# A change to a kernel

A Trainium2 kernel in raw Bass. Each change is traced through the code before it is run; then its result is given, and at the end why.

## The inputs

From the reference program:

~~~python
kernel_name = 'mk_adaln_attn_ffn_d1_seqx_r4_b85a25'
~~~

The reference program's inputs, by name, type and shape:

~~~text
x: float32 [64, 64, 512]
itok_B_1_198: int32 [64]
itok_B_0_6: int32 [64]
L0_cond_weights: float32 [200, 64, 64]
L0_attn_Wq: float32 [512, 512]
L0_attn_bq: float32 [512]
L0_attn_Wk: float32 [512, 256]
L0_attn_bk: float32 [256]
L0_attn_Wv: float32 [512, 256]
L0_attn_bv: float32 [256]
L0_attn_Wo: float32 [512, 512]
L0_attn_bo: float32 [512]
L0_attn_Wr: float32 [512, 16]
L0_attn_br: float32 [16]
L0_cond2_W: float32 [512, 512]
L0_cond2_A: float32 [8, 16, 512]
L0_cond2_Bm: float32 [8, 512, 16]
L0_cond2_scalings: float32 [8]
L0_ffn_gate_W_packed: int32 [4096, 256]
L0_ffn_gate_scales: float32 [4096, 16]
L0_ffn_up_W_packed: int32 [4096, 256]
L0_ffn_up_scales: float32 [4096, 16]
L0_ffn_down_W_packed: int32 [512, 2048]
L0_ffn_down_scales: float32 [512, 128]
~~~

## The kernel

This version passes the check below. Parts that the changes do not touch are left out, as marked.

~~~python
from contextlib import ExitStack
import numpy as np
import concourse.bass as bass
from concourse import mybir
F32 = mybir.dt.float32
F32R = mybir.dt.float32r
I32 = mybir.dt.int32
U32 = mybir.dt.uint32
BF16 = mybir.dt.bfloat16
ALU = mybir.AluOpType
ACT = mybir.ActivationFunctionType
AX_X = mybir.AxisListType.X
# ... lines 13 to 16 left out
TOK = 256
# ... lines 18 to 24 left out
HI, LO = 0, 1
THREE = [(HI, HI), (HI, LO), (LO, HI)]
def build(nc, a, out):
    B, C, D = a["x"].shape
    NCP = a["gate_packed"].shape[0]
    KC = D // P
    NB = TOK // C
    NP = NB // 2
    NT = B // NB
# ... lines 34 to 39 left out
    HALF = TILE // 2
    TOPK = C // 2
    MIXES = 4
    assert D == TILE and C == 64 and KC == 4 and NS == 4 and NQ == 4 and NF == 8 and NG == 8 and NCP == 16 and NT == 2 * NF
# ... lines 44 to 49 left out
    x_v = a["x"].rearrange("(t q b) c d -> t (b c) q d", q=NP, b=2)
    x1_v = out.rearrange("(t q b) c d -> t (b c) q d", q=NP, b=2)
    out_tiles = out.rearrange("(t e q b) c d -> t (b c) (e q) d", e=2, q=2, b=2)
    cond_rows = a["cond_weights"].rearrange("s c d -> (s c) d")
    with ExitStack() as ctx:
        def sem(name):
            return ctx.enter_context(nc.semaphore(name))
# ... lines 57 to 68 left out
        with ExitStack() as token_stage:
            sb = sb_in(token_stage)
            ps = ps_in(token_stage)
            wq = sb("wq", [P, 2, KC, 512], F32R)
            wk = sb("wk", [P, 2, KC, 256], F32R)
            wv = sb("wv", [P, 2, KC, 256], F32R)
            k_diagonal = sb("k_diagonal", [P, 2, NB, 2, 4, C], F32R)
            x_in = sb("x_in", [P, 2, NP, D], F32)
            wo = sb("wo", [P, 2, KC, 512], F32R)
            with ExitStack() as staging:
                w_stage = sb_in(staging)("w_stage", [P, 2, KC, 512], F32)
                wa_stage = sb_in(staging)("wa_stage", [P, KC, P], F32)
                wb_stage = sb_in(staging)("wb_stage", [P, D], F32)
                batch_rows_f = sb_in(staging)("batch_rows_f", [2 * NB, NB, P], F32)
            probs = sb("probs", [P, NP, KV_HEADS, 2, C], F32)
            probsT = sb("probsT", [P, KV_HEADS, P], F32)
            attnT = sb("attnT", [P, 2, KC, P], F32R)
            x1T = sb("x1T", [P, 2, KC, TOK], F32R)
            hs = sb("hs", [P, 2, KC, TOK], F32R)
            q_parts = sb("q_parts", [P, 2, 2, NB, 2, C], F32R)
            w2 = sb("w2", [P, 2, KC, 512], F32R)
            wr = sb("wr", [P, 2, KC, HEADS], F32R)
            wa = sb("wa", [P, 2, KC, P], F32R)
# ... lines 92 to 107 left out
            mix = sb("mix", [P, MIXES, NP, C], F32)
            mix_tile = sb("mix_tile", [P, 2, NP, 2, C], F32)
            x1 = sb("x1", [P, NP, D], F32)
# ... lines 111 to 115 left out
            rope_in = sb("rope_in", [P, 2, 2, TOK], F32)
            rope_sin = sb("rope_sin", [P, 2, TOK], F32)
            v_sb = sb("v_sb", [P, NP, KV_HEADS, HD], F32)
            row_max = sb("row_max", [P, NP, 2, KV_HEADS], F32)
            row_sum = sb("row_sum", [P, NP, 2, KV_HEADS], F32)
            row_inv = sb("row_inv", [P, NP, 2, KV_HEADS], F32)
            xa = sb("xa", [P, TOK], F32)
            z_sb = xa[0:HEADS, :]
            k_whole = sb("k_whole", [P, 2, TOK], F32R)
            xa_parts = sb("xa_parts", [P, 2, TOK], F32R)
            h_mats = sb("h_mats", [P, 2, NM + 1, P], F32)
            h_out = sb("h_out", [P, NM, 2, P], F32R)
            proj = [ps(f"proj{i}", [P, 512], F32) for i in range(2)]
            scores = [ps(f"scores{q}", [P, 2, KV_HEADS, C], F32) for q in range(NP)]
# ... lines 130 to 135 stand in the diff
            gu_slot = [sb(f"gu_slot{j}", [P, NM, 2, 256], F32R) for j in range(2)]
            first_tile = sb("h_in0", [P, NM, 2, 2, HALF], F32R)
            gu_slot += [sb(f"gu_slot{j}", [P, NM, 2, 256], F32R) for j in range(2, NS)]
            copy_p1 = sb("copy_p1", [P, HALF], F32)
            copy_p6 = sb("copy_p6", [P, HALF], F32)
            copy_p5 = sb("copy_p5", [P, HALF], F32)
            gate_val = sb("gate_val", [P, 2, 2, HALF], F32)
            up_val = sb("up_val", [P, 2, HALF], F32)
# ... lines 144 to 156 left out
        cond_row_ready = sem("cond_row_ready")
        mix_ld = [sem(f"mix_ld{n}") for n in range(MIXES)]
        raw_ld = [sem(f"raw_ld{n}") for n in range(4)]
        raw_hi, raw_lo = sem("raw_hi"), sem("raw_lo")
        mix_cleared, mix_ready = sem("mix_cleared"), sem("mix_ready")
        scores_full, pv_step = sem("scores_full"), sem("pv_step")
        x_ld = [sem("x_ld0"), sem("x_ld1")]
# ... lines 164 to 169 stand in the diff
        k_cleared, k_hi, k_lo, k_ready = sem("k_cleared"), sem("k_hi"), sem("k_lo"), sem("k_ready")
        q_hi, q_ready = sem("q_hi"), [sem("q_ready0"), sem("q_ready1")]
        scores_max, scores_used = sem("scores_max"), sem("scores_used")
        exp_done, sum_step, probs_ready = sem("exp_done"), sem("sum_step"), sem("probs_ready")
        pT_full, pT_used = sem("pT_full"), sem("pT_used")
        pv_full, pv_hi, pv_used = sem("pv_full"), sem("pv_hi"), sem("pv_used")
        turn_full, turn_hi, turn_used = sem("turn_full"), sem("turn_hi"), sem("turn_used")
# ... lines 177 to 191 left out
        acc_stored = [sem("acc_stored0"), sem("acc_stored1")]
        p1_full, p2_full, p6_full, p7_full = sem("p1_full"), sem("p2_full"), sem("p6_full"), sem("p7_full")
        p5_full, p3_full, p4_full = sem("p5_full"), sem("p3_full"), sem("p4_full")
        p1_copied, p6_copied, p5_copied = sem("p1_copied"), sem("p6_copied"), sem("p5_copied")
        gate_first, gate_second, up_first, up_second = sem("gate_first"), sem("gate_second"), sem("up_first"), sem("up_second")
        down_done, down_full, acc_added = sem("down_done"), sem("down_full"), sem("acc_added")
        sq_done, gin_done, tanh_done, gval_done = sem("sq_done"), sem("gin_done"), sem("tanh_done"), sem("gval_done")
# ... lines 199 to 206 stand in the diff
        PRIMED = 1
        AHEAD, BEHIND = "ahead", "behind"
        def uses_before(it, name):
            bank = BANK[name]
            def count(names):
                return sum(BANK[x] == bank for x in names)
            if isinstance(it, str) and it == AHEAD:
                return count(HEAD[:HEAD.index(name)])
            before = USES[:USES.index(name)]
            if isinstance(it, int) and it == 0:
                return count(HEAD) + count([x for x in before if x not in TAIL])
            start = count(HEAD) - count(TAIL)
            if isinstance(it, str) and it == BEHIND:
                return start + (NT - 1) * count(USES) + count(TAIL) + count(BODY) + count(TAIL[:TAIL.index(name)])
            if isinstance(it, int) and it == NT - 1:
                return start + it * count(USES) + count([x for x in before if x not in HEAD])
            return start + it * count(USES) + count(before)
        def full_wait(eng, it, name):
            eng.wait_ge(proj_full[BANK[name]], uses_before(it, name) + 1)
            return proj[BANK[name]]
        def evacuated(eng, it, name):
            eng.wait_ge(proj_free[BANK[name]], uses_before(it, name) + 1 + PRIMED)
# ... lines 229 to 235 left out
        def raw_views(j):
            _, parts, cols, n = RAW[j]
            if cols is None:
                return stages[n][:], parts[:, HI, :], parts[:, LO, :]
            return stages[n][:, :, 0:cols], parts[:, HI], parts[:, LO]
        EARLY = 3
        SLOTS = [2 if t < 2 else 1 for t in range(NT)]
        UNITS = [[divmod(u, 6) for u in range(sum(SLOTS[:t]), sum(SLOTS[:t + 1]))] for t in range(NT)]
# ... lines 244 to 248 left out
        DQ = 8
# ... lines 250 to 259 left out
        def _(sp):
            sp.sem_inc(x1_stored, PRIMED)
# ... lines 262 to 284 left out
            def route(it, t):
                evacuated(sp, it, "z")
# ... lines 287 to 302 left out
            def iteration(t):
# ... lines 304 to 315 left out
                evacuated(sp, t, "o0")
                passed()
                evacuated(sp, t, "o1")
# ... lines 319 to 334 left out
            route(AHEAD, 0)
# ... lines 336 to 340 left out
            evacuated(sp, NT - 2, "q3")
            weights_stored(1)
            load_gate_up(0, 0)
            sp.wait_ge(scores_full, NT * NP)
# ... lines 345 to 353 left out
            evacuated(sp, BEHIND, "h3")
# ... lines 355 to 360 left out
            sp.wait_ge(x1_stored, NT * 16 + PRIMED)
# ... lines 362 to 431 left out
        def _(pool):
# ... lines 433 to 448 left out
            def gather(t):
                if t >= MIXES:
                    pool.wait_ge(mix_ready, (t - MIXES + 1) * 2)
                for q in range(NP):
                    pair = t * NP + q
# ... lines 454 to 459 left out
            def split_store(c, n, step, src, parts, dst, order="p n u h -> p n u h"):
# ... lines 461 to 466 left out
                pool.tensor_copy(parts[:, :, HI, :], src).then_inc(w_step, 1)
                pool.wait_ge(w_step, step + 1)
                pool.tensor_tensor(parts[:, :, LO, :], src, parts[:, :, HI, :].bitcast(F32), ALU.subtract).then_inc(w_step, 1)
# ... lines 470 to 475 left out
            def scale_unit(c, k, last=False):
                row = ROW[k]
                s0 = c * WSTEPS + WSTEP[k]
                pool.wait_ge(dq_step, c * 6 * DQ + (k + 1) * DQ)
                pool.tensor_tensor(lut_v[:, row], lut_v[:, row], signed_scale[:].bitcast(F32), ALU.mult).then_inc(w_step, 1)
                if k < 3:
                    load_packed(c, k + 3)
                elif not last:
                    load_packed(c + 1, k - 3)
            def store_unit(c, k):
# ... lines 486 to 500 left out
                combine(s0 + 2, s2, s1, a11, ALU.subtract)
                split_store(c, n0 + 1, s0 + 3, lut_v[:, THIRD_ROW], w_parts[:, 1], w_scr[c, chunk, :, W_S1:W_S2 + 1])
                combine(s0 + 5, a21, a11, a21, ALU.subtract)
                split_store(c, n0 + 2, s0 + 6, lut_v[:, UP_ROW], w_parts[:, 0], w_scr[c, chunk, :, W_S3:W_A22 + 1])
                combine(s0 + 8, a12, a12, s2, ALU.subtract)
                split_store(c, n0 + 3, s0 + 9, lut_v[:, GATE_ROW, 1:2], w_parts[:, 1, 0:1], w_scr[c, chunk, :, W_S4:W_S4 + 1])
            def k_low(t):
                pool.wait_ge(k_hi, t + 1)
                pool.tensor_tensor(rope_in[:, 0], rope_in[:, 0], k_whole[:].bitcast(F32), ALU.subtract).then_inc(k_lo, 1)
            def q_low(t):
                pool.wait_ge(q_hi, t * 2 + 1)
                pool.tensor_tensor(q_parts[:, LO, 0].rearrange("p b r c -> p r b c"), rope_in[:, 1].rearrange("p r (b c) -> p r b c", c=C),
                                   q_parts[:, HI, 0].rearrange("p b r c -> p r b c").bitcast(F32), ALU.subtract).then_inc(q_ready[0], 1)
            def spread(it, t, c):
                s0 = (t * 2 + c) * 4
                m = h_mats[:, c]
                evacuated(pool, it, f"h{2 * c}")
                passed()
                evacuated(pool, it, f"h{2 * c + 1}")
                passed()
                pool.tensor_tensor(m[:, H_T1], m[:, H_B12], m[:, H_B11], ALU.subtract).then_inc(h_combined, 1)
                pool.tensor_tensor(m[:, H_T3], m[:, H_B22], m[:, H_B12], ALU.subtract).then_inc(h_combined, 1)
                pool.wait_ge(h_combined, s0 + 1)
                pool.tensor_tensor(m[:, H_T2], m[:, H_B22], m[:, H_T1], ALU.subtract).then_inc(h_combined, 1)
                pool.wait_ge(h_combined, s0 + 3)
                pool.tensor_tensor(m[:, H_T4], m[:, H_B21], m[:, H_T2], ALU.subtract).then_inc(h_combined, 1)
            def iteration(t):
                pool.wait_ge(x1_stored, t * 16 + PRIMED)
                passed()
                pool.wait_ge(turn_used, t * NP + PRIMED)
                passed()
                for q in range(NP):
                    ins = pool.tensor_tensor(x1[:, q, :], x_in[:, t % 2, q, :], bo[:], ALU.add)
                ins.then_inc(residual_ready, 1)
                if t > 0:
# ... lines 536 to 544 stand in the diff
                    store_unit(*UNITS[t][0])
                    scale_unit(*UNITS[t][1])
                if t > 0:
                    spread(t, t - 1, 1)
                if t < NT - 1:
                    q_low(t + 1)
            pool.wait_ge(const_ld, N_CONST * 16)
            pool.wait_ge(x_ld[0], 16)
# ... lines 553 to 555 left out
            q_low(0)
# ... lines 557 to 562 left out
            store_unit(*UNITS[NT - 1][-1])
            with pool.Fori(EARLY, NCP - 1) as c:
                for k in range(6):
                    scale_unit(c, k)
                    store_unit(c, k)
            for k in range(6):
                scale_unit(NCP - 1, k, last=True)
# ... lines 570 to 573 left out
        def _(pe):
            def passed():
                pe.sem_inc(pe_passed, 1)
            def ready(it, name):
                pe.wait_ge(proj_free[BANK[name]], uses_before(it, name) + PRIMED)
                return proj[BANK[name]], proj_full[BANK[name]]
            def products(out_ap, pairs, start=True, stop=True):
                for n, (lhsT, rhs) in enumerate(pairs):
                    ins = pe.matmul(out_ap, lhsT, rhs, start=(start and n == 0), stop=(stop and n == len(pairs) - 1))
                return ins
            def mixing(it, t, tt, par, chunks):
# ... lines 585 to 599 stand in the diff
                n = int(name[1])
                products(bank[:, 0:TOK], [(w[:, i, c, n * P:(n + 1) * P], hs[:, j, c, :]) for c in range(KC) for i, j in THREE]).then_inc(done, 1)
            def value(it, q):
                bank, done = ready(it, f"v{q}")
                products(bank[:, 0:256], [(hs[:, i, c, q * P:(q + 1) * P], wv[:, j, c, :]) for c in range(KC) for i, j in THREE]).then_inc(done, 1)
            def score(t, q):
                if not (isinstance(t, int) and t == 0):
                    pe.wait_ge(pT_used, (t - 1) * NP + q + 1)
# ... lines 608 to 610 left out
                for b in range(2):
                    for gc in range(2):
                        for i, j in THREE:
                            ins = pe.matmul(scores[q][:, b, 4 * gc:4 * gc + 4, :].rearrange("p g c -> p (g c)"),
# ... lines 615 to 617 left out
                ins.then_inc(scores_full, 1)
            def turn_probs(t, q):
                pe.wait_ge(probs_ready, t * NP + q + 1)
                for g in range(KV_HEADS):
                    ins = pe.transpose(pT[q][:, g, :], probs[:, q, g].rearrange("p b c -> p (b c)"), identity[:])
                ins.then_inc(pT_full, 1)
            def attend(it, t, q):
                pe.wait_ge(pT_used, t * NP + q + 1)
                pe.wait_ge(pv_used, t * NP + q + PRIMED)
                evacuated(pe, it, f"v{q}")
                passed()
                for b in range(2):
                    if b == 1:
                        pe.wait_ge(pv_step, t * NP + q + 1)
                        passed()
                    rows = slice(b * C, (b + 1) * C)
                    for g in range(KV_HEADS):
                        gc, i = g // 4, g % 4
                        ins = pe.matmul(pv[32 * i:32 * i + 32, gc, :, b, :], v_sb[rows, q, g, :], probsT[rows, g, :],
                                        start=True, stop=True, tile_position=(b * C, 32 * i))
                    ins.then_inc(pv_step if b == 0 else pv_full, 1)
            def turn_rows(it, t, q):
                evacuated(pe, it, f"o{q}")
                pe.wait_ge(turn_used, t * NP + q + PRIMED)
                for c in range(KC):
                    ins = pe.transpose(turn[:, c, :], x1[:, q, c * P:(c + 1) * P], identity[:])
                ins.then_inc(turn_full, 1)
            def out_proj(it, t, q):
                bank, done = ready(it, f"o{q}")
                pe.wait_ge(pv_used, t * NP + q + 1 + PRIMED)
                products(bank[:], [(attnT[:, i, c, :], wo[:, j, c, :]) for c in range(KC) for i, j in THREE]).then_inc(done, 1)
            def adapter_ranks(it, t):
                bank, done = ready(it, "xa")
                pe.wait_ge(turn_used, (t + 1) * NP + PRIMED)
                products(bank[:, 0:TOK], [(wa[:, i, c, :], x1T[:, j, c, :]) for c in range(KC) for i, j in THREE]).then_inc(done, 1)
            def hidden_main(it, n):
                bank, done = ready(it, f"h{n}")
                products(bank[:, 0:TOK], [(w2[:, i, c, n * P:(n + 1) * P], x1T[:, j, c, :]) for c in range(KC) for i, j in THREE], stop=False)
            def hidden_adapter(n):
                products(proj[BANK[f"h{n}"]][:, 0:TOK], [(wb[:, i, n * P:(n + 1) * P], xa_parts[:, j, :]) for i, j in THREE],
                         start=False).then_inc(proj_full[BANK[f"h{n}"]], 1)
# ... lines 659 to 661 left out
                pe.wait_ge(xa_lo, t + 1)
                hidden_adapter(0)
                hidden_adapter(1)
            def hidden_rest(it):
                for n in (2, 3):
                    hidden_main(it, n)
                    hidden_adapter(n)
            def iteration(t, par, tt_next, do_tail=True, do_head=True):
# ... lines 670 to 677 stand in the diff
                    pe.wait_ge(half, t + 1)
                score(t, 0)
                if do_tail:
                    adapter_ranks(it, t - 1)
                score(t, 1)
                if do_tail:
# ... lines 684 to 694 stand in the diff
                if do_tail:
                    hidden_rest(it)
                if not do_tail:
                    pe.wait_ge(raw_lo, SPLIT["wo"])
                out_proj(it, t, 0)
                attend(it, t, 1)
                if do_head:
                    for n in range(4):
# ... lines 703 to 713 stand in the diff
            pe.wait_ge(raw_lo, SPLIT["wq"])
            for name in ("q0", "q1", "q2", "q3"):
                project(AHEAD, name, wq)
            iteration(0, 0, 0, do_tail=False)
            pe.wait_ge(raw_lo, len(RAW))
            for t in range(1, NT - 1):
                iteration(t, t % 2, (t + 1) // 2)
            iteration(NT - 1, 1, 0, do_head=False)
# ... lines 722 to 724 left out
            def product(bank, j, par, w, h, start=True):
                pairs = [(gu_slot[j][:, w, u, c * P:(c + 1) * P], h_in[par][:, h, c, v, :]) for c in range(2) for u, v in THREE]
                for n, (lhsT, rhs) in enumerate(pairs):
                    ins = pe.matmul(bank[:, 0:HALF], lhsT, rhs, start=(start and n == 0), stop=(n == len(pairs) - 1), skip_group_check=True)
                return ins
            def down_piece(i, j, tc, first=False):
                if j == 0 and not first:
                    pe.wait_ge(acc_added, (i - 1) * NQ + tc + 1)
                for m, (u, v) in enumerate(THREE):
                    ins = pe.matmul(down[tc][:].rearrange("p (k h) -> p k h", k=2), inter_parts[:, j % 2, u, tc * P:(tc + 1) * P], d_slot[j][:, :, v, :],
                                    start=(j == 0 and m == 0), stop=(j == NS - 1 and m == 2))
                if j == NS - 1:
                    ins.then_inc(down_full, 1)
                elif tc == NQ - 1:
                    ins.then_inc(down_done, 1)
            def ffn_step(g, pair, par, j, first=False):
# ... lines 741 to 743 left out
                do_down = j >= 2 or not first
                first_down = first and j >= 2
# ... lines 746 to 748 left out
                if j >= 2 or not first:
                    pe.wait_ge(gate_second, n - 1)
                product(bank_a[j % 2], j, par, W_A11, H_B11).then_inc(p1_full, 1)
                if j >= 1 or not first:
# ... lines 753 to 761 left out
                if j >= 1 or not first:
# ... lines 763 to 779 left out
            for j in range(NS):
                if j == 2:
                    for name in ("h2", "h3"):
                        evacuated(pe, BEHIND, name)
                ffn_step(0, 0, 0, j, first=True)
# ... lines 785 to 798 left out
        def _(act):
            def split(j):
                stage, hi, lo = raw_views(j)
                act.wait_ge(raw_ld[RAW[j][3]], (len(stage_uses(j)) + 1) * 16)
                act.activation(hi, stage, ACT.Copy).then_inc(raw_hi, 1)
            def mix_diagonal(t, par):
                act.wait_ge(mix_ld[t % MIXES], (t // MIXES + 1) * NP * 16)
# ... lines 806 to 815 stand in the diff
            def rope_bias(it, t, c):
                name = ROPE[c]
                bank = full_wait(act, it, name)
                bias = bk[:, c:c + 1] if c < 2 else bq[:, c - 2:c - 1]
                if c >= 4:
                    act.wait_ge(k_ready, t + 1)
                act.activation(rope_in[:, c // 2 % 2, c % 2, :], bank[:, 0:TOK], ACT.Identity, bias=bias).then_inc(proj_free[BANK[name]], 1)
            def k_high(t):
                act.wait_ge(rope_done, t * 3 + 1)
                act.activation(k_whole[:], rope_in[:, 0], ACT.Copy).then_inc(k_hi, 1)
            def k_place(t):
                act.wait_ge(k_hi, t + 1)
                for part, src in ((HI, k_whole), (LO, rope_in[:, 0])):
                    if part == LO:
                        act.wait_ge(k_lo, t + 1)
                    for i in range(4):
                        rows = slice(32 * i, 32 * i + 32)
                        ins = act.activation(k_diagonal[rows, part, :, :, i, :], src[rows].rearrange("p k (b c) -> p b k c", c=C), ACT.Copy)
                ins.then_inc(k_ready, 1)
            def q_high(t, gc):
                act.wait_ge(rope_done, t * 3 + gc + 2)
                act.activation(q_parts[:, HI, gc].rearrange("p b r c -> p r b c"), rope_in[:, 1 - gc].rearrange("p r (b c) -> p r b c", c=C),
                               ACT.Copy).then_inc(q_hi, 1)
            def exp(t, q):
                act.wait_ge(scores_used, t * NP + q + 1)
                act.activation(probs[:, q], probs[:, q], ACT.Exp, scale=ATT_SCALE).then_inc(exp_done, 1)
            def probs_turned(t, q):
                act.wait_ge(pT_full, t * NP + q + 1)
                act.activation(probsT[:], pT[q], ACT.Copy).then_inc(pT_used, 1)
            def heads_high(t, q):
                act.wait_ge(pv_full, t * NP + q + 1)
                act.activation(attnT[:, HI].rearrange("p k n -> p (k n)"), pv[:].rearrange("p g r b c -> p (g r b c)"), ACT.Copy).then_inc(pv_hi, 1)
            def rows_high(t, q):
                act.wait_ge(turn_full, t * NP + q + 1)
                act.activation(x1T[:, HI, :, q * P:(q + 1) * P], turn[:], ACT.Copy).then_inc(turn_hi, 1)
            def ranks(it):
                evacuated(act, it, "xa")
                act.activation(xa_parts[:, HI, :], xa[:], ACT.Copy).then_inc(xa_hi, 1)
            def hidden(it, t, n):
                bank = full_wait(act, it, f"h{n}")
# ... lines 856 to 859 left out
                act.activation(dst, bank[:, 0:TOK].rearrange("p (q c) -> p q c", q=NP), ACT.Copy).then_inc(proj_free[BANK[f"h{n}"]], 1)
            def hidden_high(t, c):
# ... lines 862 to 866 left out
                act.activation(h_out[:, :, HI, :], h_mats[:, c, 0:NM, :], ACT.Copy).then_inc(h_hi, 1)
            def iteration(t, par, do_tail=True, do_head=True):
                it = t
                if do_head:
                    mix_diagonal(t + 1, 1 - par)
                exp(t, 0)
                if do_tail:
                    ranks(it)
                    hidden(it, t - 1, 0)
# ... lines 876 to 885 stand in the diff
                    rope_bias(it, t + 1, 0)
                    rope_bias(it, t + 1, 1)
                probs_turned(t, 1)
                if do_tail:
                    hidden_high(t - 1, 0)
                    hidden(it, t - 1, 2)
                if do_head:
                    k_high(t + 1)
                if do_tail:
                    hidden(it, t - 1, 3)
                if do_head:
                    k_place(t + 1)
                heads_high(t, 1)
# ... lines 899 to 909 stand in the diff
            split(1)
            act.wait_ge(mix_cleared, 1)
# ... lines 912 to 918 stand in the diff
            rope_bias(AHEAD, 0, 0)
            rope_bias(AHEAD, 0, 1)
            split(5)
            act.wait_ge(k_cleared, 1)
            k_high(0)
            rope_bias(AHEAD, 0, 2)
            rope_bias(AHEAD, 0, 3)
            k_place(0)
            q_high(0, 0)
            rope_bias(AHEAD, 0, 4)
            rope_bias(AHEAD, 0, 5)
            split(6)
            q_high(0, 1)
# ... lines 932 to 935 left out
            iteration(NT - 1, 1, do_head=False)
            ranks(BEHIND)
            for n in range(KC):
# ... lines 939 to 946 left out
            def inter_high(n, b):
                act.wait_ge(inter_done, n + 1)
                act.activation(inter_parts[:, b, HI, :], inter[:].rearrange("p q c -> p (q c)"), ACT.Copy).then_inc(inter_hi, 1)
# ... lines 950 to 954 left out
            def ffn_tile(i, first=False):
                for j in range(NS):
                    b, n = j % 2, i * NS + j
                    started = j > 0 or not first
# ... lines 959 to 961 left out
                    act.activation(copy_p1[:], bank_a[b][:, 0:HALF], ACT.Copy).then_inc(p1_copied, 1)
# ... lines 963 to 967 left out
                    act.activation(copy_p6[:], bank_a[b][:, 0:HALF], ACT.Copy).then_inc(p6_copied, 1)
                    if started:
                        if j == 3 or not first:
                            parts_free(i, j)
                        inter_high(n - 1, 1 - b)
                    if first and j < 2:
# ... lines 974 to 977 left out
                    act.activation(copy_p5[:], bank_a[b][:, 0:HALF], ACT.Copy).then_inc(p5_copied, 1)
                    act.wait_ge(p3_full, n + 1)
                    act.activation(gate_val[:, b, 1, :], bank_a[b][:, 0:HALF], ACT.Copy).then_inc(gate_second, 1)
            ffn_tile(0, first=True)
# ... lines 982 to 989 left out
        def _(dve):
            for q in (*proj_free, pv_used, turn_used):
                dve.sem_inc(q, PRIMED)
# ... lines 993 to 997 left out
            def dequantise(c, k, first, last):
                b = k % 3
                base = (c * 6 + k) * DQ
                start = isinstance(c, int) and c == 0
                for o in range(first, last):
                    if o == 0:
                        dve.wait_ge(packed_ld[b], packed_count(c, k))
                        if k > 0 or not start:
                            dve.wait_ge(dq_step, base)
                        dve.tensor_scalar(magnitude[:, 0], packed[:, b, :], 0, 7, ALU.logical_shift_right, ALU.bitwise_and).then_inc(dq_step, 1)
                    elif o == 1:
                        dve.tensor_scalar(magnitude[:, 1], packed[:, b, :], 4, 7, ALU.logical_shift_right, ALU.bitwise_and).then_inc(dq_step, 1)
                    elif o == 2:
                        if k > 0:
                            dve.wait_ge(w_step, c * WSTEPS + WSTEP[k - 1] + 1)
                        elif not start:
                            dve.wait_ge(w_step, c * WSTEPS - WSTEPS + WSTEP[5] + 1)
                        dve.tensor_scalar(signed_scale[:, 0], packed[:, b, :], 28, -2 ** 31, ALU.logical_shift_left, ALU.bitwise_and).then_inc(dq_step, 1)
                    elif o == 3:
                        dve.tensor_scalar(signed_scale[:, 1], packed[:, b, :], 24, -2 ** 31, ALU.logical_shift_left, ALU.bitwise_and).then_inc(dq_step, 1)
                    elif o == 4:
                        dve.wait_ge(dq_step, base + 2)
                        dve.tensor_scalar(lut_line[:], magnitude[:], 2.0, -8.0, ALU.mult, ALU.add).then_inc(dq_step, 1)
                    elif o == 5:
                        dve.wait_ge(dq_step, base + 4)
                        dve.tensor_tensor(signed_scale[:], signed_scale[:], scales[:, b, :].bitcast(I32).unsqueeze(1).to_broadcast([P, 2, 256]),
                                          ALU.bitwise_xor).then_inc(dq_step, 1)
                    elif o == 6:
                        dve.wait_ge(dq_step, base + 5)
                        dve.scalar_tensor_tensor(lut_line[:], magnitude[:], -2.0, lut_line[:], ALU.add, ALU.max).then_inc(dq_step, 1)
                    else:
                        dve.wait_ge(dq_step, base + 7)
                        if k == 0 and not start:
                            dve.wait_ge(w_step, c * WSTEPS)
                        elif k == 1:
                            dve.wait_ge(w_step, c * WSTEPS + WSTEP[1])
                        elif k >= 4:
                            dve.wait_ge(w_step, c * WSTEPS + WSTEP[4])
                        dve.scalar_tensor_tensor(lut_v[:, ROW[k]], magnitude[:], 0.5, lut_line[:], ALU.mult, ALU.max).then_inc(dq_step, 1)
            def split(j):
# ... lines 1038 to 1049 stand in the diff
                    return buf.rearrange("p k (b c) -> p (k b) c", c=C)
                s0 = (t * 3 + n) * 3
                if not (isinstance(t, int) and t == 0 and n == 0):
                    dve.wait_ge(rope_done, t * 3 + n)
                    passed()
                for c in (2 * n, 2 * n + 1):
                    evacuated(dve, it, ROPE[c])
                    passed()
                dve.stream_shuffle(rope_sin[:], values, [(i + HD // 2) % HD for i in range(HD)]).then_inc(rope_step, 1)
                dve.wait_ge(rope_step, s0 + 1)
                dve.tensor_tensor(by_position(values), by_position(values), cos[:].unsqueeze(1).to_broadcast([P, 2 * NB, C]), ALU.mult).then_inc(rope_step, 1)
                dve.tensor_tensor(by_position(rope_sin[:]), by_position(rope_sin[:]), sin[:].unsqueeze(1).to_broadcast([P, 2 * NB, C]), ALU.mult).then_inc(rope_step, 1)
                dve.wait_ge(rope_step, s0 + 3)
                dve.tensor_tensor(values, values, rope_sin[:], ALU.add).then_inc(rope_done, 1)
            def q_low(t):
                dve.wait_ge(q_hi, t * 2 + 2)
                dve.tensor_tensor(q_parts[:, LO, 1].rearrange("p b r c -> p r b c"), rope_in[:, 0].rearrange("p r (b c) -> p r b c", c=C),
                                  q_parts[:, HI, 1].rearrange("p b r c -> p r b c").bitcast(F32), ALU.subtract).then_inc(q_ready[1], 1)
# ... lines 1068 to 1081 left out
            def value(it, q):
                bank = full_wait(dve, it, f"v{q}")
                dve.tensor_tensor(v_sb[:, q].rearrange("p g d -> p (g d)"), bank[:, 0:256], bv[:], ALU.add).then_inc(proj_free[BANK[f"v{q}"]], 1)
            def softmax_shift(t, q):
                dve.wait_ge(scores_full, t * NP + q + 1)
                dve.tensor_reduce(row_max[:, q], scores[q][:], AX_X, ALU.max).then_inc(scores_max, 1)
                dve.wait_ge(scores_max, t * NP + q + 1)
                dve.tensor_tensor(probs[:, q].rearrange("p g b c -> p b g c"), scores[q][:],
                                  row_max[:, q].unsqueeze(3).to_broadcast([P, 2, KV_HEADS, C]), ALU.subtract).then_inc(scores_used, 1)
            def softmax_sum(t, q):
                dve.wait_ge(exp_done, t * NP + q + 1)
                dve.tensor_reduce(row_sum[:, q], probs[:, q].rearrange("p g b c -> p b g c"), AX_X, ALU.add).then_inc(sum_step, 1)
                dve.wait_ge(sum_step, (t * NP + q) * 2 + 1)
                dve.reciprocal(row_inv[:, q], row_sum[:, q]).then_inc(sum_step, 1)
            def normalise(t, q):
                dve.wait_ge(sum_step, (t * NP + q) * 2 + 2)
                pr = probs[:, q].rearrange("p g b c -> p b g c")
                dve.tensor_tensor(pr, pr, row_inv[:, q].unsqueeze(3).to_broadcast([P, 2, KV_HEADS, C]), ALU.mult).then_inc(probs_ready, 1)
            def heads_low(t, q):
                dve.wait_ge(pv_hi, t * NP + q + 1)
                dve.tensor_tensor(attnT[:, LO].rearrange("p k n -> p (k n)"), pv[:].rearrange("p g r b c -> p (g r b c)"),
                                  attnT[:, HI].rearrange("p k n -> p (k n)").bitcast(F32), ALU.subtract).then_inc(pv_used, 1)
            def rows_low(t, q):
                dve.wait_ge(turn_hi, t * NP + q + 1)
                hi, lo = (x1T[:, u, :, q * P:(q + 1) * P] for u in (HI, LO))
                dve.tensor_tensor(lo, turn[:], hi.bitcast(F32), ALU.subtract).then_inc(turn_used, 1)
            def add_residual(it, t, q):
                bank = full_wait(dve, it, f"o{q}")
                if q == 0:
                    dve.wait_ge(residual_ready, t + 1)
                dve.tensor_tensor(x1[:, q, :], bank[:], x1[:, q, :], ALU.add).then_inc(proj_free[BANK[f"o{q}"]], 1)
            def mask_ranks(it, t):
                bank = full_wait(dve, it, "xa")
                dve.tensor_tensor(xa[:].rearrange("p (b c) -> p b c", c=C), bank[:, 0:TOK].rearrange("p (b c) -> p b c", c=C),
                                  adapter_mask[:, bass.ds(t * NB, NB)].unsqueeze(2).to_broadcast([P, NB, C]), ALU.mult).then_inc(proj_free[BANK["xa"]], 1)
            def ranks_low(t):
                dve.wait_ge(xa_hi, t + 1)
                dve.tensor_tensor(xa_parts[:, LO, :], xa[:], xa_parts[:, HI, :].bitcast(F32), ALU.subtract).then_inc(xa_lo, 1)
            def hidden_low(t, c):
                dve.wait_ge(h_hi, t * 2 + c + 1)
                dve.tensor_tensor(h_out[:, :, LO, :], h_mats[:, c, 0:NM, :], h_out[:, :, HI, :].bitcast(F32), ALU.subtract).then_inc(h_lo, 1)
            def iteration(t, do_tail=True, do_head=True):
                it = t
                first, second = UNITS[t][0], (UNITS[t] + [None])[1]
                value(it, 0)
                value(it, 1)
                softmax_shift(t, 0)
                dequantise(*first, 0, 4)
                if do_tail:
                    mask_ranks(it, t - 1)
                softmax_sum(t, 0)
                if do_tail:
                    ranks_low(t - 1)
# ... lines 1135 to 1147 stand in the diff
                    rope(it, t + 1, 0)
                if do_tail:
                    hidden_low(t - 1, 0)
                if second is not None:
                    dequantise(*second, 4, DQ)
                add_residual(it, t, 0)
                if do_head:
                    top_keys(t + 1)
# ... lines 1156 to 1168 stand in the diff
            dve.wait_ge(const_ld, N_CONST * 16)
# ... lines 1170 to 1176 stand in the diff
            rope(AHEAD, 0, 1)
            top_keys(0)
            rope(AHEAD, 0, 2)
            split(6)
            q_low(0)
            split(7)
            iteration(0, do_tail=False)
            for t in range(1, NT - 1):
                iteration(t)
            iteration(NT - 1, do_head=False)
# ... lines 1187 to 1205 left out
            def inter_low(n, b):
                dve.wait_ge(inter_hi, n + 1)
                dve.tensor_tensor(inter_parts[:, b, LO, :], inter[:].rearrange("p q c -> p (q c)"), inter_parts[:, b, HI, :].bitcast(F32), ALU.subtract) \
# ... lines 1209 to 1220 left out
            def ffn_tile(pair, par, first=False, block_c=None, turn=0):
                i = pair * 2 + par
                o = turn * PER_TILE
                def dequantised(o, count):
                    if block_c is not None:
                        dequantise(block_c, o // DQ, o % DQ, o % DQ + count)
                    return o + count
                for j in range(NS):
                    b, n = j % 2, i * NS + j
                    started = j > 0 or not first
# ... lines 1231 to 1236 left out
                    if j == 2 and not first:
# ... lines 1238 to 1241 left out
                    if first and j < 2:
                        hidden_low(NT - 1, j)
                    up_from_s3(n)
                    if j == 1 and not first:
                        add_down(i - 1, 1 - par, pair + par, (0, 1))
                    o = dequantised(o, OPS[j][1])
            def four_tiles(quarter, block_c=None, first=False):
                for r in range(4):
                    ffn_tile(quarter * 2 + r // 2, r % 2, first=(first and r == 0), block_c=block_c, turn=r)
            assert 4 * PER_TILE == 6 * DQ
            four_tiles(0, block_c=EARLY, first=True)
# ... lines 1253 to 1270 left out
def kernel(**inputs):
# ... lines 1272 to 1278 left out
    B, C, D = x.shape
    MLP = get("L0_ffn_gate_W_packed").shape[0]
    NCP = MLP // 256
    NB = TOK // C
# ... lines 1283 to 1343 left out
~~~

## The check

Each version is built for the chip and then run in the instruction-level simulator with its race detector on. The run must end, and the outputs must be finite and agree with the reference within bounds. A version can fail by a data race, a semaphore race, a deadlock, NaN or inf, wrong values, a read of memory that it has not written, or a refusal by the build. The simulator fills memory that was never written with NaN and refuses most reads of bytes that still belong to an earlier tile. The race detector takes semaphore waits and drains, with what follows from them, as order. Queue order serves between TensorE's matmuls and transposes, except in the row-tile case below; on another engine it does not order a compute instruction's write after an earlier compute instruction's read, whatever the distance. It also counts as data races, when nothing orders them, two engines on one PSUM bank and 32-partition quadrant, reads included; two matmuls from different row tiles of one tiling mode into one bank and quadrant; and two Pool instructions in which different Q7 cores both read or both write the same 16 partitions, the cores being counted from each operand's start partition. A wait on an engine's compute instruction covers its earlier compute instructions. Most reads of SBUF or PSUM bytes last written under another tensor's name are refused, padding included.

## Change 1, to the kernel above

~~~diff
--- before.py
+++ after.py
@@ -130,6 +130,7 @@
             pT = [bank[:].rearrange("p b (h e) c -> p (b h) (e c)", e=2) for bank in scores]
             pv = ps("pv", [P, 2, 2, 2, C], F32)
             turn = ps("turn", [P, KC, P], F32)
+            hs_bank = turn[:].rearrange("p k n -> p (k n)")
         with ExitStack() as ffn_stage:
             sb = sb_in(ffn_stage)
             ps = ps_in(ffn_stage)
@@ -164,6 +165,7 @@
         proj_full = [sem("proj_full0"), sem("proj_full1")]
         proj_free = [sem("proj_free0"), sem("proj_free1")]
         hs_hi = sem("hs_hi")
+        mix_full, mix_used = sem("mix_full"), sem("mix_used")
         z_stored, z_ld = sem("z_stored"), sem("z_ld")
         topk_step, bias_ready, bias_stored, bias_ld = sem("topk_step"), sem("bias_ready"), sem("bias_stored"), sem("bias_ld")
         rope_step, rope_done = sem("rope_step"), sem("rope_done")
@@ -199,8 +201,8 @@
         inter_done, inter_hi, inter_ready = sem("inter_done"), sem("inter_hi"), sem("inter_ready")
         TAIL = ["xa", "h0", "h1", "h2", "h3"]
         BODY = ["v0", "v1", "o0", "o1"]
-        HEAD = ["hs0", "hs1", "hs2", "hs3", "z", "k0", "k1", "q0", "q1", "q2", "q3"]
-        USES = ["v0", "v1", "xa", "h0", "h1", "hs0", "hs1", "hs2", "hs3", "z", "k0", "k1", "h2", "h3", "o0",
+        HEAD = ["hs0", "hs1", "z", "k0", "k1", "q0", "q1", "q2", "q3"]
+        USES = ["v0", "v1", "xa", "h0", "h1", "hs0", "hs1", "z", "k0", "k1", "h2", "h3", "o0",
                 "q0", "q1", "q2", "q3", "o1"]
         BANK = {name: n % 2 for n, name in enumerate(USES)}
         ROPE = ("k0", "k1", "q0", "q1", "q2", "q3")
@@ -536,9 +538,9 @@
                     store_unit(*UNITS[t - 1][-1])
                 if t + MIXES < NT:
                     gather(t + MIXES)
-                scale_unit(*UNITS[t][0])
                 if t > 0:
                     spread(t, t - 1, 0)
+                scale_unit(*UNITS[t][0])
                 if t < NT - 1:
                     k_low(t + 1)
                 if len(UNITS[t]) > 1:
@@ -585,15 +587,19 @@
                 pe.wait_ge(x_ld[par], (tt + 1) * 16)
                 pe.wait_ge(mix_ready, t * 2 + 2)
                 for c in chunks:
-                    bank, done = ready(it, f"hs{c}")
+                    if c < 2:
+                        bank, done = ready(it, f"hs{c}")
+                    else:
+                        pe.wait_ge(turn_used, max(t - 1, 0) * NP + PRIMED)
+                        bank, done = hs_bank[:, (c - 2) * TOK:(c - 1) * TOK], mix_full
                     for q in range(NP):
                         ins = pe.matmul(bank[:, q * P:(q + 1) * P], x_in[:, par, q, c * P:(c + 1) * P],
                                         mix_tile[:, par, q].rearrange("p b c -> p (b c)"), start=True, stop=True)
-                    ins.then_inc(done, 1)
-            def routing(it):
+                    if c != 2:
+                        ins.then_inc(done, 1)
+            def routing(it, t):
                 bank, done = ready(it, "z")
-                evacuated(pe, it, "hs2")
-                evacuated(pe, it, "hs3")
+                pe.wait_ge(mix_used, t + 1)
                 products(bank[0:HEADS, 0:TOK], [(wr[:, i, c, :], hs[:, j, c, :]) for c in range(KC) for i, j in THREE]).then_inc(done, 1)
             def project(it, name, w):
                 bank, done = ready(it, name)
@@ -670,8 +676,8 @@
                 it = t
                 if not do_tail:
                     pe.wait_ge(raw_lo, SPLIT["wv"])
-                value(it, 0)
-                value(it, 1)
+                    value(it, 0)
+                    value(it, 1)
                 pe.wait_ge(bias_ld, (t + 1) * 16)
                 pe.wait_ge(k_ready, t + 1)
                 for half in q_ready:
@@ -684,11 +690,10 @@
                     hidden_first(it, t - 1)
                 turn_probs(t, 0)
                 if do_head:
-                    mixing(it, t + 1, tt_next, 1 - par, (0, 1))
+                    mixing(it, t + 1, tt_next, 1 - par, range(KC))
                 attend(it, t, 0)
                 if do_head:
-                    mixing(it, t + 1, tt_next, 1 - par, (2, 3))
-                    routing(it)
+                    routing(it, t + 1)
                     project(it, "k0", wk)
                     project(it, "k1", wk)
                 turn_probs(t, 1)
@@ -703,11 +708,15 @@
                         project(it, f"q{n}", wq)
                 turn_rows(it, t, 0)
                 out_proj(it, t, 1)
+                if do_head:
+                    value(it + 1, 0)
                 turn_rows(it, t, 1)
+                if do_head:
+                    value(it + 1, 1)
             mixing(AHEAD, 0, 0, 0, range(KC))
             pe.wait_ge(const_made, 1)
             pe.wait_ge(raw_lo, SPLIT["wr"])
-            routing(AHEAD)
+            routing(AHEAD, 0)
             pe.wait_ge(raw_lo, SPLIT["wk"])
             for name in ("k0", "k1"):
                 project(AHEAD, name, wk)
@@ -806,10 +815,12 @@
                 for b in range(2):
                     rows = slice(b * C, (b + 1) * C)
                     act.activation(mix_tile[rows, par, :, b, :], mix[rows, t % MIXES, :, :], ACT.Copy).then_inc(mix_ready, 1)
-            def mixed(it, chunks):
-                for c in chunks:
+            def mixed(it, t):
+                for c in range(2):
                     bank = full_wait(act, it, f"hs{c}")
                     act.activation(hs[:, HI, c, :], bank[:, 0:TOK], ACT.Copy).then_inc(hs_hi, 1)
+                act.wait_ge(mix_full, t + 1)
+                act.activation(hs[:, HI, 2:KC, :].rearrange("p c n -> p (c n)"), hs_bank, ACT.Copy).then_inc(hs_hi, 1)
             def logits(it):
                 bank = full_wait(act, it, "z")
                 act.activation(z_sb, bank[0:HEADS, 0:TOK], ACT.Identity, bias=br[:, 0:1]).then_inc(proj_free[BANK["z"]], 1)
@@ -876,10 +887,8 @@
                     hidden(it, t - 1, 1)
                 probs_turned(t, 0)
                 if do_head:
-                    mixed(it, (0, 1))
+                    mixed(it, t + 1)
                 exp(t, 1)
-                if do_head:
-                    mixed(it, (2, 3))
                 heads_high(t, 0)
                 if do_head:
                     logits(it)
@@ -899,11 +908,12 @@
                 if do_head:
                     for n in (2, 3, 4, 5):
                         rope_bias(it, t + 1, n)
+                rows_high(t, 0)
+                if do_head:
+                    q_high(t + 1, 0)
                 if do_tail:
                     hidden_high(t - 1, 1)
-                rows_high(t, 0)
-                if do_head:
-                    q_high(t + 1, 0)
+                if do_head:
                     q_high(t + 1, 1)
                 rows_high(t, 1)
             split(0)
@@ -912,7 +922,7 @@
             mix_diagonal(0, 0)
             split(2)
             split(3)
-            mixed(AHEAD, range(KC))
+            mixed(AHEAD, 0)
             act.wait_ge(const_ld, N_CONST * 16)
             logits(AHEAD)
             split(4)
@@ -1038,12 +1048,15 @@
                 stage, hi, lo = raw_views(j)
                 dve.wait_ge(raw_hi, j + 1)
                 dve.tensor_tensor(lo, stage, hi.bitcast(F32), ALU.subtract).then_inc(raw_lo, 1)
-            def mixed(t, chunks):
-                for c in chunks:
+            def mixed(t):
+                for c in range(2):
                     name = f"hs{c}"
-                    dve.wait_ge(hs_hi, t * KC + c + 1)
+                    dve.wait_ge(hs_hi, t * 3 + c + 1)
                     dve.tensor_tensor(hs[:, LO, c, :], proj[BANK[name]][:, 0:TOK], hs[:, HI, c, :].bitcast(F32), ALU.subtract) \
                        .then_inc(proj_free[BANK[name]], 1)
+                dve.wait_ge(hs_hi, t * 3 + 3)
+                dve.tensor_tensor(hs[:, LO, 2:KC, :].rearrange("p c n -> p (c n)"), hs_bank, hs[:, HI, 2:KC, :].rearrange("p c n -> p (c n)").bitcast(F32), ALU.subtract) \
+                   .then_inc(mix_used, 1)
             def rope(it, t, n):
                 values = rope_in[:, n % 2]
                 def by_position(buf):
@@ -1135,13 +1148,12 @@
                 normalise(t, 0)
                 softmax_shift(t, 1)
                 if do_head:
-                    mixed(t + 1, (0, 1))
-                dequantise(*first, 4, DQ)
-                if do_head:
-                    mixed(t + 1, (2, 3))
+                    mixed(t + 1)
+                dequantise(*first, 4, DQ - 2)
                 softmax_sum(t, 1)
                 normalise(t, 1)
                 heads_low(t, 0)
+                dequantise(*first, DQ - 2, DQ)
                 if second is not None:
                     dequantise(*second, 0, 4)
                 if do_head:
@@ -1156,13 +1168,13 @@
                 heads_low(t, 1)
                 if do_head:
                     rope(it, t + 1, 1)
+                    rope(it, t + 1, 2)
+                add_residual(it, t, 1)
+                rows_low(t, 0)
+                if do_head:
+                    q_low(t + 1)
                 if do_tail:
                     hidden_low(t - 1, 1)
-                rows_low(t, 0)
-                add_residual(it, t, 1)
-                if do_head:
-                    rope(it, t + 1, 2)
-                    q_low(t + 1)
                 rows_low(t, 1)
             for j in range(4):
                 split(j)
@@ -1170,7 +1182,7 @@
             dve.tensor_copy(batch_rows[:], batch_rows_f[:])
             dve.tensor_scalar(adapter_mask[:], adapter_of[:], columns[:, 1:2], adapter_scale[:, 0:1],
                               ALU.is_equal, ALU.mult).then_inc(const_made, 1)
-            mixed(0, range(KC))
+            mixed(0)
             split(4)
             rope(AHEAD, 0, 0)
             split(5)
~~~

### Trace

1. The hunks in order.
- Adds `hs_bank`, a [P, 512] fp32 view of the PSUM tensor `turn` (4 × 128 × 4 B = 2 KiB, one bank).
- Adds semaphores `mix_full` and `mix_used`.
- Drops `hs2`, `hs3` from HEAD and USES; this feeds BANK and `uses_before`.
- Pool: `spread(t, t-1, 0)` moves before `scale_unit`.
- PE `mixing`: chunks 2, 3 go to `hs_bank` after `turn_used >= max(t-1,0)*NP + PRIMED`; chunk 3 increments `mix_full`. `routing` waits on `mix_used`.
- PE `iteration`: `value(it+1, q)` moves to the end of the previous iteration; all four mixing chunks come before `attend(it,t,0)`.
- ACT `mixed`: three `hs_hi` increments, the third copy reads `hs_bank`; `rows_high`, `q_high`, `hidden_high` reordered.
- DVE `mixed`: three steps, `mix_used`; `dequantise` split at DQ-2; tail reordered.

2. Constants and banks. TOK 256, C 64: NB 4, NP 2, NT 16. New USES has 18 names: bank 0 holds v0, xa, h1, hs1, k0, h2, o0, q1, q3; bank 1 holds v1, h0, hs0, z, k1, h3, q0, q2, o1. Removing two adjacent names keeps every parity. Does PE issue in that order per bank? Iteration t: xa, h0, h1, hs0, hs1, z, k0, k1, h2, h3, o0, q0..q3, o1, then v0(t+1), v1(t+1). That matches. HEAD counts: bank 0 four, bank 1 five; TAIL: three and two; start is 1 and 3. `value(1,0)` waits on `proj_free0 >= 1+9+0+1 = 11`. Bank 0 increments before it: prime 1, HEAD 4, iteration 0 (v0, hs1, k0, o0, q1, q3) 6, total 11. For it = 15 the count is 1+135+0+1, the same rule. Counts agree.

3. Is the `turn_used` wait in `mixing` enough? `turn_used` starts at 1 and `rows_low(t,q)` adds 1. In iteration t the argument is t+1, so the wait is 2t+1.
- AHEAD: 1, nothing has used `turn`.
- Iteration 0: 1. The previous readers are ACT and DVE `mixed` of tile 0; `routing(AHEAD,0)` waited `mix_used >= 1`, and that DVE instruction waited `hs_hi >= 3`.
- Iteration 7: 15, reached after `rows_low(6,1)`, which follows `rows_high(6,1)` through `turn_hi`.
- Iteration 14: 29, after `rows_low(13,1)`.
All readers of the earlier transposes are done.

4. Do the transposes overwrite `hs_bank` early? `turn_rows(it,t,0)` follows `routing(it,t+1)` on PE, which waited `mix_used >= t+2`. ACT reads after `mix_full >= t+1`, DVE after `hs_hi >= 3t+3`, so no two engines meet in the bank. The view keeps the tensor name `turn`, and the four matmuls cover columns 0–127, 128–255, 256–383, 384–511 before the read. Each has `start=True, stop=True`; the Trainium skill, "PSUM — Partial Sum Buffer", states that the first flag clears bits and not data, and nothing accumulates here. Operands: fp32 PSUM output, one PSUM input on DVE, `hs[:, HI, 2:4, :]` merges to 512 contiguous elements. Legal.

5. Overwriting `hs` while PE still reads it. ACT writes `hs` of tile t+1 after PE's mixing increment in iteration t. The readers of tile t (routing, k, q, `value(t,·)`) are issued earlier on PE, and a wait on a PE instruction covers its earlier ones. `value(t+1,q)` reads tile t+1 after `routing` waited `mix_used`, the last of DVE's three writes. `hs_hi` is 3 per tile: tile 0 gives 1, 2, 3; tile 15 gives 46, 47, 48.

6. Does the earlier PE `value` loosen `v_sb`? DVE `value(t+1,q)` stays at the top of its iteration. It follows `heads_low(t,1)`, which waited through `pv_hi` and `pv_full` on `attend(t,1)`. The overwrite is ordered.

7. Cycles around the end of an iteration. PE `value(t+1,0)` needs q3 freed by ACT `rope_bias(5)`, which needs q3 full and `k_ready`; both come earlier. `turn_rows(t,1)` needs o1 freed by `add_residual(t,1)` and `rows_low(t,0)`. DVE order: `rope(1)`, `rope(2)`, `add_residual(1)`, `rows_low(0)`. `rope(2)` needs q2, q3 from ACT; `rows_low(0)` needs `rows_high(t,0)`, which needs `turn_rows(t,0)`, issued before `out_proj(1)`. `value(t+1,1)` needs only o1. DVE `q_low` needs `q_high(t+1,1)`, behind `hidden_high(t-1,1)` on ACT; the waits of `hidden_high` are left out. DVE `hidden_low(t-1,1)` follows on `h_hi`. No printed cycle.

8. Mid-iteration cycles. Mixing needs h0 and h1 freed by ACT `hidden`, ahead of `mixed`. DVE `mixed` precedes `softmax_sum(t,1)`; ACT `exp(t,1)` follows ACT `mixed`, which needs PE only. `routing` needs DVE `mixed`, which needs nothing later on PE. Pool `scale_unit` waits on the eighth dequantise step, now behind `heads_low(t,0)`, which needs `attend(t,0)` and `heads_high(t,0)`; neither waits on Pool's later work. That step's `w_step` wait concerns earlier units, and `store_unit(*UNITS[t-1][-1])` stands earlier on Pool. `k_low(t+1)` follows; DVE `rope(0)` comes after the dequantise. `spread(0)` needs only h0, h1. Free of cycles.

9. Does moving `rope(it,t+1,2)` up race on `rope_in[:, 0]` or `rope_sin`? It waits `rope_done >= 3t'+2` and q2, q3 evacuated. ACT wrote that slot after `k_ready`, covering `k_low` and `k_place`. `rope_sin` reuse after `rope(1)` is closed by the `rope_done` wait. `q_high(t+1,1)` waits `rope_done >= 3t'+3`.

10. `z_sb` is `xa[0:HEADS]`. `logits(it)` writes it after z full; PE `hidden_first` waited `xa_lo`, so `ranks_low` has read `xa`. DVE `mask_ranks` of the next iteration follows `top_keys`, whose lines, like SP `route`, are left out; their relative order is unchanged.

11. `x_in` reuse. The mixing reads of chunks 2, 3 were formerly tied to `proj_free`. SP's printed waits are on z, o0, o1, q3; z full follows all mixing matmuls on PE. The remaining SP lines are left out; no printed line names `hs2` or `hs3` any more.

12. Did the DVE reorder drop an implied order on `x1`? `add_residual(t,1)` writes `x1[:,1]`; `add_residual(t,0)` earlier waited `residual_ready`. Pool's next write, in iteration t+1, waits `turn_used >= 2t+3`. On `h_mats[:,0]`: ACT `hidden(t+1,·,0)` overwrites after `hidden_low(·,0)`, ordered through PE's later waits on DVE. For `h_mats[:,1]`, `hidden_low(t-1,1)` still precedes `rows_low(t,1)`, on which `adapter_ranks` waits with `turn_used`. `h_out` reuse depends on the left-out waits of `hidden_high`, keyed by (t, c), whose sequence is unchanged.

13. `dequantise` split. Steps 6 and 7 keep their own waits `base+5`, `base+7`; the next unit's step 0 waits `base`. The order of `dq_step` increments is the same.

14. Weighing. No printed line gives a race, a miscounted wait or a cycle. The riskiest new access is the mixing matmul into `hs_bank` while `turn` is shared with the transposes; it is closed by `pe.wait_ge(turn_used, max(t - 1, 0) * NP + PRIMED)` and, in the other direction, by `pe.wait_ge(mix_used, t + 1)`. The residual risk lies in left-out waits of `hidden_high` and SP. The forecast is a pass.

Verdict before the run: it passes the check (chance of passing: 82 in 100).

### Result

The version passed the check. It also gave the right result on a Trainium2 chip.

## Why change 1 passed

A near version failed with a data race:

~~~text
PsumBankConflict: PSUM bank conflict (core 0): DVE READ(turn) and the earlier Activation READ(turn) both use PSUM bank 7, partitions 0-31, and nothing orders them: the earlier instruction is Activation instruction #10 and engine DVE is only synchronized with Activation instructions through #9.
Prior Instruction I-9664 : ACT Activation wait:S[mix_full]>=1 out=[dt.float32r@hs_set+768:[[2048, 128], [1, 256]]] in=[dt.float32@turn_set+256:[[512, 128], [1, 256]], 0, 1, 0] func=ActivationFunctionType.Copy  update:S[hs_hi]++1
[cut]
~~~

From that version to this one (the hunks that bear on the fault; 4 others are left out):

~~~diff
--- before.py
+++ after.py
@@ -600,5 +600,5 @@
             def routing(it, t):
                 bank, done = ready(it, "z")
-                pe.wait_ge(mix_used, t * 2 + 2)
+                pe.wait_ge(mix_used, t + 1)
                 products(bank[0:HEADS, 0:TOK], [(wr[:, i, c, :], hs[:, j, c, :]) for c in range(KC) for i, j in THREE]).then_inc(done, 1)
             def project(it, name, w):
@@ -816,12 +816,10 @@
                     rows = slice(b * C, (b + 1) * C)
                     act.activation(mix_tile[rows, par, :, b, :], mix[rows, t % MIXES, :, :], ACT.Copy).then_inc(mix_ready, 1)
-            def mixed(it, t, chunks):
-                for c in chunks:
-                    if c < 2:
-                        bank = full_wait(act, it, f"hs{c}")
-                    else:
-                        act.wait_ge(mix_full, t + 1)
-                        bank = hs_bank[:, (c - 2) * TOK:(c - 1) * TOK]
+            def mixed(it, t):
+                for c in range(2):
+                    bank = full_wait(act, it, f"hs{c}")
                     act.activation(hs[:, HI, c, :], bank[:, 0:TOK], ACT.Copy).then_inc(hs_hi, 1)
+                act.wait_ge(mix_full, t + 1)
+                act.activation(hs[:, HI, 2:KC, :].rearrange("p c n -> p (c n)"), hs_bank, ACT.Copy).then_inc(hs_hi, 1)
             def logits(it):
                 bank = full_wait(act, it, "z")
@@ -1051,10 +1049,13 @@
                 dve.wait_ge(raw_hi, j + 1)
                 dve.tensor_tensor(lo, stage, hi.bitcast(F32), ALU.subtract).then_inc(raw_lo, 1)
-            def mixed(t, chunks):
-                for c in chunks:
-                    bank, used = (proj[BANK[f"hs{c}"]][:, 0:TOK], proj_free[BANK[f"hs{c}"]]) if c < 2 else \
-                                 (hs_bank[:, (c - 2) * TOK:(c - 1) * TOK], mix_used)
-                    dve.wait_ge(hs_hi, t * KC + c + 1)
-                    dve.tensor_tensor(hs[:, LO, c, :], bank, hs[:, HI, c, :].bitcast(F32), ALU.subtract).then_inc(used, 1)
+            def mixed(t):
+                for c in range(2):
+                    name = f"hs{c}"
+                    dve.wait_ge(hs_hi, t * 3 + c + 1)
+                    dve.tensor_tensor(hs[:, LO, c, :], proj[BANK[name]][:, 0:TOK], hs[:, HI, c, :].bitcast(F32), ALU.subtract) \
+                       .then_inc(proj_free[BANK[name]], 1)
+                dve.wait_ge(hs_hi, t * 3 + 3)
+                dve.tensor_tensor(hs[:, LO, 2:KC, :].rearrange("p c n -> p (c n)"), hs_bank, hs[:, HI, 2:KC, :].rearrange("p c n -> p (c n)").bitcast(F32), ALU.subtract) \
+                   .then_inc(mix_used, 1)
             def rope(it, t, n):
                 values = rope_in[:, n % 2]
~~~

The weak place is `hs_bank`, a view of `turn` (4 × 128 × 4 B = 2 KiB, one bank) that ACT and DVE both read. The Trainium skill, "PSUM — Partial Sum Buffer", states that two engines on one bank and quadrant collide, reads and disjoint columns included; message and page agree.

The near version copied chunks 2 and 3 separately. DVE's chunk 2 waited `hs_hi >= t * KC + c + 1`, which is 3 for tile 0, while ACT's chunk 3 copy, the fourth increment, read the same bank. The message matches: I-9664 reads `turn_set+256`, 256 columns, after `mix_full>=1`, and is Activation instruction #10 while DVE is synchronized through #9. The DVE instruction is cut; it is likely the chunk 2 subtract. Before the change each chunk held a `proj` bank alone, so the per-chunk wait sufficed.

Here ACT reads all 512 columns in one instruction, the third `hs_hi` increment of the tile, and `dve.wait_ge(hs_hi, t * 3 + 3)` holds DVE's single read behind it. PE's reuse is closed by `pe.wait_ge(mix_used, t + 1)` before `turn_rows`, and by `pe.wait_ge(turn_used, max(t - 1, 0) * NP + PRIMED)` before the mixing matmuls, with `mix_used >= 1` covering iteration 0.

The trace in hindsight. Step 4 decided it: DVE reads `hs_bank` after `hs_hi >= 3t+3`, ACT's only read of the bank for that tile; at tile 0 the near version waited for the same 3, but there ACT's last read of the bank was the fourth increment. Step 14 named PE's write as riskiest; the fault seen lay between the two readers. Step 2's counts (11, 137) and step 3's (1, 15, 29) recount correctly. Step 11's list of SP's printed waits is not complete: it omits `h3`, `scores_full` and `x1_stored`, which does not change its argument.

Step 12 is true but stops short in "For `h_mats[:,1]`, `hidden_low(t-1,1)` ... on which `adapter_ranks` waits": ACT `hidden` writes `h_mats`, and one tie runs `rows_low(t,1)`, `adapter_ranks`, then the h banks' `proj_full`; the conclusion stands through that chain.

Steps 7, 10, 11 and 12 rested on left-out lines (`hidden_high`, `top_keys`, SP); the run's pass, which ended without a deadlock or a race report, settles them for the check.

To carry over. When two results move into one PSUM bank that ScalarE and VectorE both read in the same quadrants, check that each read by the one engine is ordered against every read of the bank by the other, not only against those of its own columns.
